# A change to a kernel

A Trainium2 kernel in Tile for eight cores. Each change is traced through the code before it is run; then its result is given, and at the end why.

## The inputs

From the reference program:

~~~python
kernel_name = 'mk_vit_tower_d1_tok_img1024_r4_9f3988'
~~~

The reference program's inputs, by name, type and shape, before any split over the cores:

~~~text
x: bfloat16 [4, 512, 256, 4]
L0_tok_weight: bfloat16 [256, 4]
L0_tok_weighted_sum: bfloat16 [256, 256]
L0_attn_W_qkv: bfloat16 [256, 768]
L0_attn_b_qkv: bfloat16 [768]
L0_attn_W_proj: bfloat16 [256, 256]
L0_attn_b_proj: bfloat16 [256]
L0_ffn_Wr: bfloat16 [256, 8]
L0_ffn_br: bfloat16 [8]
L0_ffn_W1: bfloat16 [8, 256, 1024]
L0_ffn_b1: bfloat16 [8, 1024]
L0_ffn_W2: bfloat16 [8, 1024, 256]
L0_ffn_b2: bfloat16 [8, 256]
~~~

## The kernel

This version passes the check below.

~~~python
import contextlib
import numpy as np
import ml_dtypes
from concourse import mybir
import concourse.bass as bass
from concourse.kernels.custom_comms import mesh
F = mybir.dt.float32
B = mybir.dt.bfloat16
I32 = mybir.dt.int32
AF = mybir.ActivationFunctionType
OP = mybir.AluOpType
AX = mybir.AxisListType
GROUPS = [list(range(8))]
BF = ml_dtypes.bfloat16
def input_shard_spec():
    return {"x": (("core_a", "core_b"), None, None, None)}
def _slopes():
    s = np.array([2.0 ** (-0.5 * (i + 1)) for i in range(16)], np.float32)
    return s.astype(BF).astype(np.float32)
def _constants():
    sl = _slopes()
    iloc = np.arange(256, dtype=np.float32)
    qc = np.zeros((2, 128, 4, 256), np.float32)
    kc = np.zeros((128, 4, 512), np.float32)
    for h in range(16):
        t, r = h // 4, 32 * (h % 4)
        for par in range(2):
            qc[par, r + 16, t, 128:] = sl[h]
            qc[par, r + 17, t, 128:] = -iloc[128:]
            qc[par, r + 18, t, :] = par * sl[h]
            qc[par, r + 19, t, :] = -iloc * par
        kc[r + 16, t, 0:128] = iloc[:128]
        kc[r + 17, t, 0:128] = sl[h]
        kc[r + 18, t, 256:] = iloc - 256
        kc[r + 19, t, 256:] = sl[h]
    p = np.arange(128)
    tri = np.minimum(p[None, :] - p[:, None], 0).astype(np.float32)
    slopes = np.array([2.0 ** (-0.5 * (i + 1)) for i in range(16)])
    decay = np.exp(slopes[None, :, None] * np.minimum(p[:, None, None] - p[None, None, :], 0)).astype(np.float32)
    eye = np.eye(128, dtype=np.float32)
    upper = (p[:, None] < p[None, :]).astype(np.float32)
    iota1 = np.broadcast_to(np.arange(1, 257, dtype=np.float32), (128, 256))
    misc = np.concatenate([eye, tri, upper, iota1], axis=1)
    pmask = np.zeros((8, 128, 8), np.float32)
    for r in range(8):
        pmask[r, :, :r] = 1.0
    onehot = np.zeros((8, 8, 256), np.float32)
    for e in range(8):
        onehot[e, e, :] = 1.0
    return qc, kc, decay, misc, pmask, onehot
def kernel(tc, ins, outs):
    nc = tc.nc
    qc_np, kc_np, se_np, misc_np, pmask_np, oh_np = _constants()
    qc_d = nc.inline_tensor(qc_np.astype(BF), name="c_qc")
    kc_d = nc.inline_tensor(kc_np.astype(BF), name="c_kc")
    se_d = nc.inline_tensor(se_np.astype(BF), name="c_se")
    misc_d = nc.inline_tensor(misc_np.astype(BF), name="c_misc")
    pmask_d = nc.inline_tensor(pmask_np, name="c_pmask")
    oh_d = nc.inline_tensor(oh_np.astype(BF), name="c_oh")
    xin = ins["x"][:, :, :, :].rearrange("b t i d -> (b t) (i d)")
    with (
        tc.tile_pool(name="sb", bufs=1) as sb,
        tc.tile_pool(name="wk", bufs=2) as wk,
        nc.allow_non_contiguous_dma(reason="small bias vectors"),
        contextlib.ExitStack() as phase,
    ):
        pbig = phase.enter_context(tc.tile_pool(name="pbig", bufs=2, space=bass.MemoryType.PSUM))
        psm = phase.enter_context(tc.tile_pool(name="psm", bufs=2, space=bass.MemoryType.PSUM))
        pacc = phase.enter_context(tc.tile_pool(name="pacc", bufs=2, space=bass.MemoryType.PSUM))
        def big(shape, dt=F):
            return pbig.tile(shape, dt, name="big", tag="big")
        def sm(shape, dt=F):
            return psm.tile(shape, dt, name="sm", tag="sm")
        def acc(shape, dt=F):
            return pacc.tile(shape, dt, name="acc", tag="acc")
        ET = mybir.EngineType
        pid = nc.sync.partition_id()
        half = pid % 2
        identt = sb.tile([128, 128], B, name="identt")
        wsb = sb.tile([128, 2, 256], B, name="wsb")
        wsm = sb.tile([128, 2, 4], B, name="wsm")
        xs = [sb.tile([128, 2, 1024], B, name=f"x{hf}") for hf in range(2)]
        wqkv = sb.tile([128, 2, 768], B, name="wqkv")
        qc = sb.tile([128, 4, 256], B, name="qc")
        kc = sb.tile([128, 4, 512], B, name="kc")
        decay = sb.tile([128, 16, 128], B, name="decay")
        misc = sb.tile([128, 640], B, name="misc")
        bv = sb.tile([128, 2], B, name="bv")
        wproj = sb.tile([128, 2, 256], B, name="wproj")
        bproj = sb.tile([1, 256], B, name="bproj")
        br = sb.tile([128, 8], B, name="br")
        wr = sb.tile([128, 2, 8], B, name="wr")
        pmask = sb.tile([128, 8], F, name="pmask")
        b1p = sb.tile([128, 1024], B, name="b1p")
        b2p = sb.tile([128, 256], B, name="b2p")
        ohp = sb.tile([128, 8, 256], B, name="ohp")
        w1 = [sb.tile([128, 2, 1024], B, name=f"w1_{e}") for e in range(8)]
        w2 = [sb.tile([128, 8, 256], B, name=f"w2_{e}") for e in range(8)]
        bqkv = ins["L0_attn_b_qkv"]
        junk = sb.tile([128, 512], B, name="junk")
        brow = sb.tile([1, 2, 16, 32], B, name="brow")
        quarter = sb.tile([1, 2], B, name="quarter")
        nc.vector.memset(junk[:], 0.0)
        nc.vector.memset(brow[:], 0.0)
        nc.vector.memset(quarter[:, 0:1], 0.25)
        nc.vector.memset(quarter[:, 1:2], 1.0)
        wqk = sb.tile([128, 2, 2, 16, 32], B, name="wqk")
        nc.gpsimd.memset(wqk[:], 0.0)
        with tc.manual_schedule(engines={ET.SP}):
            nc.scalar.dma_start(out=identt[:], in_=misc_d[:, 0:128])
            nc.scalar.dma_start(out=wsb[:], in_=ins["L0_tok_weighted_sum"][:, :].rearrange("(b p) i -> p b i", p=128))
            nc.scalar.dma_start(out=wsm[:], in_=ins["L0_tok_weight"][:, :].rearrange("(b p) d -> p b d", p=128))
            for t in range(2):
                nc.sync.dma_start(out=xs[0][:, t, :], in_=xin[bass.ds(half * 256 + t * 128, 128), :])
            nc.sync.dma_start(out=xs[1][:], in_=xin[bass.ds((1 - half) * 256, 256), :].rearrange("(t p) f -> p t f", p=128))
            nc.scalar.dma_start(out=wqkv[:], in_=ins["L0_attn_W_qkv"][:, :].rearrange("(b p) f -> p b f", p=128))
            nc.sync.dma_start(out=qc[:], in_=qc_d[bass.ds(half, 1), :, :, :].rearrange("o p t q -> p (o t) q"))
            nc.scalar.dma_start(out=brow[:, :, :, 0:16], in_=bqkv[0:512].rearrange("(o w h d) -> o w h d", o=1, w=2, d=16))
            nc.sync.dma_start(out=kc[:], in_=kc_d[:, :, :])
            nc.sync.dma_start(out=bv[:], in_=bqkv[512:768].rearrange("(b p) -> p b", p=128))
            nc.sync.dma_start(out=decay[:], in_=se_d[:, :, :])
            nc.sync.dma_start(out=misc[:, 128:640], in_=misc_d[:, 128:640])
            nc.sync.dma_start(out=wproj[:], in_=ins["L0_attn_W_proj"][:, :].rearrange("(b p) f -> p b f", p=128))
            nc.sync.dma_start(out=bproj[:], in_=ins["L0_attn_b_proj"][:].rearrange("(o c) -> o c", o=1))
            nc.sync.dma_start(out=br[:], in_=ins["L0_ffn_br"][:].partition_broadcast(128))
            nc.sync.dma_start(out=wr[:], in_=ins["L0_ffn_Wr"][:, :].rearrange("(b p) e -> p b e", p=128))
            nc.sync.dma_start(out=pmask[:], in_=pmask_d[bass.ds(pid, 1), :, :].rearrange("o p r -> (o p) r"))
            for e in range(8):
                nc.sync.dma_start(out=w1[e][:], in_=ins["L0_ffn_W1"][e, :, :].rearrange("(k p) h -> p k h", p=128))
                nc.sync.dma_start(out=w2[e][:], in_=ins["L0_ffn_W2"][e, :, :].rearrange("(k p) h -> p k h", p=128))
        ident = identt[:]
        upper = misc[:, 256:384]
        iota1 = misc[:, 384:640]
        dg = sb.tile([128, 2, 4, 128], B, name="dg")
        wsmf = sb.tile([128, 2, 4], F, name="wsmf")
        wt_hi = sb.tile([128, 2, 4, 256], B, name="wt_hi")
        wt_lo = sb.tile([128, 2, 4, 256], B, name="wt_lo")
        va = sb.tile([128, 4, 16, 17], B, name="va")
        mhalf = sb.tile([128, 2], F, name="mhalf")
        bqkf = sb.tile([128, 2, 4], F, name="bqkf")
        hnT = sb.tile([128, 2, 512], B, name="hnT")
        hres = sb.tile([128, 2, 256], F, name="hres")
        qa = sb.tile([128, 4, 256], B, name="qa")
        ka = sb.tile([128, 4, 512], B, name="ka")
        wflat = wqk[:].rearrange("p c w h d -> p c w (h d)")
        wbb = sb.tile([128, 2, 128], B, name="wbb")
        oT = [sb.tile([128, 2, 256], B, name=f"oT{i}") for i in range(2)]
        osb = [sb.tile([128, 2, 256], B, name=f"osb{i}") for i in range(2)]
        eye2 = sb.tile([128, 2, 256], B, name="eye2")
        ones = sb.tile([128, 128], B, name="ones")
        avg = sb.tile([128, 128], B, name="avg")
        identf = sb.tile([128, 128], F, name="identf")
        wrc = sb.tile([128, 2, 8], F, name="wrc")
        wrs = sb.tile([128, 2, 2, 8], B, name="wrs")
        wpT = sb.tile([128, 2, 256], B, name="wpT")
        wpr = sb.tile([128, 2, 8], F, name="wpr")
        wprs = sb.tile([128, 2, 2, 8], B, name="wprs")
        hrT = sb.tile([128, 2, 256], F, name="hrT")
        def token_weights(ib, ob, ps):
            nc.tensor.matmul(ps, wsb[:, ob, ib * 128:(ib + 1) * 128], dg[:, ob], start=True, stop=True)
            return wt_hi[:, ib, :, ob * 128:(ob + 1) * 128], wt_lo[:, ib, :, ob * 128:(ob + 1) * 128]
        xT = {}
        def turn_x(hf, t, copy):
            xp = (sm if hf == 0 else acc)([128, 8, 128], B)
            for ib in range(2):
                for d in range(4):
                    src = xs[hf][:, t, :].rearrange("p (b i d) -> p b i d", b=2, d=4)[:, ib, :, d]
                    nc.tensor.transpose(xp[:, ib * 4 + d, :], src, ident)
            xT[hf, t] = sb.tile([128, 8, 128], B, name=f"xT{hf}{t}")
            copy(xT[hf, t][:], xp[:])
        hps, hns = {}, {}
        stat = {}
        def tokens(hf, t, pool):
            hp = pool([128, 256])
            hps[hf, t] = hp
            for c in range(8):
                nc.tensor.matmul(hp[:], xT[hf, t][:, c, :], wt_hi[:, c // 4, c % 4, :], start=(c == 0), stop=(c == 7), skip_group_check=True)
        def moments(hf, t):
            hp = hps[hf, t]
            st = wk.tile([128, 6], F, name="st")
            mv = wk.tile([128, 2], F, name="mv")
            rstd = wk.tile([128, 1], F, name="rstd")
            nc.vector.bn_stats(st[:], hp[:])
            nc.vector.bn_aggr(mv[:], st[:])
            nc.vector.tensor_scalar(rstd[:], mv[:, 1:2], 1e-5, None, op0=OP.add)
            nc.gpsimd.tensor_tensor(rstd[:], rstd[:], mhalf[:, 0:1], op=OP.pow)
            stat[hf, t] = mv, rstd
        def normal(hf, t):
            hp, (mv, rstd) = hps[hf, t], stat[hf, t]
            hn = wk.tile([128, 256], B, name="hn")
            nc.vector.tensor_scalar(hn[:], hp[:], mv[:, 0:1], rstd[:], op0=OP.subtract, op1=OP.mult)
            hns[hf, t] = hn
        def turn_h(hf, t):
            tp = (big if hf == 0 else sm)([128, 2, 128], B)
            for cb in range(2):
                nc.tensor.transpose(tp[:, cb, :], hns[hf, t][:, cb * 128:(cb + 1) * 128], ident)
            c0 = hf * 256 + t * 128
            nc.vector.tensor_copy(hnT[:, :, c0:c0 + 128], tp[:])
        def queries(t, pool=sm):
            ps = pool([128, 256])
            for cb in range(2):
                nc.tensor.matmul(ps[:], wflat[:, cb, 0, t * 128:(t + 1) * 128], hnT[:, cb, 0:256], start=(cb == 0), stop=(cb == 1))
            nc.vector.scalar_tensor_tensor(qa[:, t, :], ps[:], bqkf[:, 0, t:t + 1], qc[:, t, :], op0=OP.add, op1=OP.add)
        def keys(hf, t, pool=sm):
            ps = pool([128, 256])
            cs = slice(hf * 256, hf * 256 + 256)
            for cb in range(2):
                nc.tensor.matmul(ps[:], wflat[:, cb, 1, t * 128:(t + 1) * 128], hnT[:, cb, cs], start=(cb == 0), stop=(cb == 1))
            nc.vector.scalar_tensor_tensor(ka[:, t, cs], ps[:], bqkf[:, 1, t:t + 1], kc[:, t, cs], op0=OP.add, op1=OP.add)
        def values(hf):
            ps = sm([128, 2, 256])
            for t in range(2):
                for cb in range(2):
                    c0 = hf * 256 + t * 128
                    nc.tensor.matmul(ps[:, t, :], hnT[:, cb, c0:c0 + 128], wqkv[:, cb, 512:768], start=(cb == 0), stop=(cb == 1))
            nc.scalar.copy(va[:, hf * 2:hf * 2 + 2, :, 0:16], ps[:].rearrange("p t (h d) -> p t h d", d=16))
        pv = []
        pts = {}
        def router_weights():
            ps = sm([128, 8])
            for cb in range(2):
                nc.tensor.matmul(ps[:], avg[:], wr[:, cb, :], start=(cb == 0), stop=(cb == 1))
            for cb in range(2):
                nc.vector.tensor_tensor(wrc[:, cb, :], wr[:, cb, :], ps[:], op=OP.subtract)
            nc.vector.tensor_copy(wrs[:, :, 0, :], wrc[:])
            nc.vector.tensor_tensor(wrs[:, :, 1, :], wrc[:], wrs[:, :, 0, :], op=OP.subtract)
            tp = sm([128, 2, 256], B)
            for a in range(2):
                for b in range(2):
                    nc.tensor.transpose(tp[:, b, a * 128:(a + 1) * 128], wproj[:, a, b * 128:(b + 1) * 128], ident)
            nc.vector.tensor_copy(wpT[:], tp[:])
        def router_fold():
            ps = sm([128, 2, 8])
            for a in range(2):
                for b in range(2):
                    for i in range(2):
                        nc.tensor.matmul(ps[:, a, :], wpT[:, b, a * 128:(a + 1) * 128], wrs[:, b, i, :], start=(b == 0 and i == 0), stop=(b == 1 and i == 1))
            nc.vector.tensor_copy(wpr[:], ps[:])
            nc.vector.tensor_copy(wprs[:, :, 0, :], wpr[:])
            nc.vector.tensor_tensor(wprs[:, :, 1, :], wpr[:], wprs[:, :, 0, :], op=OP.subtract)
        def residual(t):
            hp = hps[0, t]
            for c in range(8):
                nc.tensor.matmul(hp[:], xT[0, t][:, c, :], wt_lo[:, c // 4, c % 4, :], start=False, stop=False, skip_group_check=True)
            for cb in range(2):
                nc.tensor.matmul(hp[:], bv[:, cb:cb + 1].to_broadcast([128, 128]), wproj[:, cb, :], start=False, stop=False, skip_group_check=True)
            nc.tensor.matmul(hp[:], ones[0:1, :], bproj[:], start=False, stop=True, skip_group_check=True)
            nc.scalar.copy(hres[:, t, :], hp[:])
        def residual_turn():
            for cb in range(2):
                tp = sm([128, 2, 128])
                for q in range(2):
                    nc.tensor.transpose(tp[:, q, :], hres[:, q, cb * 128:(cb + 1) * 128], identf[:])
                nc.vector.tensor_copy(hrT[:, cb, :], tp[:].rearrange("p q t -> p (q t)"))
        def scores(hf, pair):
            t, g = pair // 2, (pair % 2) * 2
            pt = sb.tile([128, 2, 2, 256], B, name=f"pt{hf}{pair}", tag="pt", bufs=6)
            ps = big([128, 2, 2, 256])
            for k in range(2):
                for a in range(2):
                    r = 32 * (g + a)
                    nc.tensor.matmul(ps[:, a, k, :], ka[r:r + 32, t, (hf * 2 + k) * 128:(hf * 2 + k + 1) * 128], qa[r:r + 32, t, :], start=True, stop=True, tile_position=(r, 0))
            nc.scalar.activation(pt[:], ps[:], AF.Exp)
            pts[hf, pair] = pt
        def fade(pair):
                pt = pts[0, pair]
                dgl = pt[:].rearrange("p a k (s q) -> p a (k s) q", q=128)[:, :, 0::3, :]
                nc.gpsimd.tensor_tensor(dgl, dgl, decay[:, pair * 2:pair * 2 + 2, :].unsqueeze(2).to_broadcast([128, 2, 2, 128]), op=OP.mult)
        def weighted(hf, pair):
            pt = pts[hf, pair]
            for a in range(2):
                h = pair * 2 + a
                for q in range(2):
                    for k in range(2):
                        if len(pv) < 2:
                            pv.append(acc([128, 16, 17]))
                        nc.tensor.matmul(pv[q][:, h, :], pt[:, a, k, q * 128:(q + 1) * 128], va[:, hf * 2 + k, h, :], start=(hf == 0 and h == 0 and k == 0), stop=(hf == 1 and k == 1), skip_group_check=True)
        with tc.manual_schedule(engines={ET.PE, ET.DVE, ET.Activation, ET.Pool}):
            wu = big([128, 512])
            for i in range(9):
                nc.tensor.matmul(wu[:], junk[:, 0:128], junk[:], start=True, stop=True)
            nc.gpsimd.memset(mhalf[:], -0.5)
            nc.vector.tensor_copy(wsmf[:], wsm[:])
            for ob in range(2):
                for d in range(4):
                    if ob == 1 and d >= 2:
                        nc.gpsimd.tensor_scalar(dg[:, ob, d, :], ident, wsmf[:, ob, d:d + 1], 0.0, op0=OP.mult, op1=OP.add)
                    else:
                        nc.vector.tensor_scalar(dg[:, ob, d, :], ident, wsmf[:, ob, d:d + 1], None, op0=OP.mult)
            lows = []
            for ob in range(2):
                for ib in range(2):
                    ps = (big, acc)[ob]([128, 512])
                    hi, lo = token_weights(ib, ob, ps[:])
                    if ib == 0:
                        nc.scalar.copy(hi, ps[:])
                    else:
                        nc.vector.tensor_copy(hi, ps[:])
                    lows.append((lo, ps, hi))
            turn_x(0, 0, nc.vector.tensor_copy)
            turn_x(0, 1, nc.scalar.copy)
            for lo, ps, hi in lows[2:]:
                nc.vector.tensor_tensor(lo, ps[:], hi, op=OP.subtract)
            nc.gpsimd.memset(va[:, :, :, 16:17], 1.0)
            for cb in range(2):
                nc.gpsimd.tensor_scalar(wqk[:, cb, 0, :, 0:16], wqkv[:, cb, 0:256].rearrange("p (h d) -> p h d", d=16), 0.25, 0.0, op0=OP.mult, op1=OP.add)
                nc.gpsimd.tensor_copy(wqk[:, cb, 1, :, 0:16], wqkv[:, cb, 256:512].rearrange("p (h d) -> p h d", d=16))
            nc.gpsimd.memset(ones[:], 1.0)
            tokens(0, 0, sm)
            moments(0, 0)
            bp = acc([128, 2, 4])
            for w_ in range(2):
                for t in range(4):
                    nc.tensor.matmul(bp[:, w_, t:t + 1], brow[:, w_, t * 4:(t + 1) * 4, :], quarter[:, w_:w_ + 1], start=True, stop=True)
            nc.scalar.copy(bqkf[:], bp[:])
            tokens(0, 1, sm)
            turn_x(1, 0, nc.scalar.copy)
            turn_x(1, 1, nc.scalar.copy)
            moments(0, 1)
            normal(0, 0)
            nc.vector.tensor_tensor(lows[0][0], lows[0][1][:], lows[0][2], op=OP.subtract)
            normal(0, 1)
            nc.vector.tensor_tensor(lows[1][0], lows[1][1][:], lows[1][2], op=OP.subtract)
            nc.gpsimd.memset(avg[:], 1.0 / 256.0)
            nc.gpsimd.tensor_copy(identf[:], ident)
            nc.gpsimd.memset(wbb[:], 0.0)
            nc.gpsimd.memset(eye2[:], 0.0)
            for i in range(2):
                nc.gpsimd.tensor_copy(eye2[:, i, i * 128:(i + 1) * 128], ident)
                nc.gpsimd.memset(oT[i][:], 0.0)
                nc.gpsimd.memset(osb[i][:], 0.0)
            nc.gpsimd.memset(b1p[:], 0.0)
            nc.gpsimd.memset(b2p[:], 0.0)
            nc.gpsimd.memset(ohp[:], 0.0)
            nc.sync.dma_start(out=b1p[0:8, :], in_=ins["L0_ffn_b1"][:, :])
            nc.sync.dma_start(out=b2p[0:8, :], in_=ins["L0_ffn_b2"][:, :])
            nc.sync.dma_start(out=ohp[0:8, :, :], in_=oh_d[:, :, :])
            turn_h(0, 0)
            tokens(1, 0, acc)
            turn_h(0, 1)
            queries(0, big)
            keys(0, 0, big)
            scores(0, 0)
            moments(1, 0)
            scores(0, 1)
            residual(0)
            residual(1)
            queries(1)
            keys(0, 1)
            tokens(1, 1, acc)
            values(0)
            normal(1, 0)
            moments(1, 1)
            queries(2)
            keys(0, 2)
            scores(0, 2)
            normal(1, 1)
            fade(0)
            turn_h(1, 0)
            scores(0, 3)
            fade(1)
            queries(3)
            keys(0, 3)
            turn_h(1, 1)
            weighted(0, 0)
            scores(0, 4)
            fade(2)
            keys(1, 0)
            weighted(0, 1)
            scores(0, 5)
            fade(3)
            values(1)
            weighted(0, 2)
            scores(0, 6)
            fade(4)
            keys(1, 1)
            weighted(0, 3)
            scores(0, 7)
            fade(5)
            keys(1, 2)
            weighted(0, 4)
            scores(1, 0)
            fade(6)
            keys(1, 3)
            weighted(0, 5)
            scores(1, 1)
            fade(7)
            weighted(0, 6)
            scores(1, 2)
            weighted(1, 0)
            router_weights()
            scores(1, 3)
            weighted(0, 7)
            weighted(1, 1)
            scores(1, 4)
            weighted(1, 2)
            router_fold()
            scores(1, 5)
            weighted(1, 3)
            residual_turn()
            scores(1, 6)
            weighted(1, 4)
            scores(1, 7)
            weighted(1, 5)
            weighted(1, 6)
            weighted(1, 7)
        h2 = sb.tile([128, 2, 256], F, name="h2")
        xnb = sb.tile([128, 2, 256], B, name="xnb")
        st2 = sb.tile([128, 2, 6], F, name="st2")
        mv2 = sb.tile([128, 2, 2], F, name="mv2")
        rstd2 = sb.tile([128, 2], F, name="rstd2")
        lg = sb.tile([128, 2, 8], F, name="lg")
        rs = sb.tile([128, 2, 16], F, name="rs")
        y = sb.tile([128, 2, 256], B, name="y")
        yT = [sb.tile([128, 2, 128], B, name=f"yT{q}") for q in range(2)]
        okm = sb.tile([128, 32], F, name="okm")
        okc = sb.tile([128, 1], F, name="okc")
        okb = sb.tile([128, 1], B, name="okb")
        bad = sb.tile([1, 4], I32, name="bad")
        pp = [None, None]
        def project():
            for q in range(2):
                nc.vector.reciprocal(rs[:, q, :], pv[q][:, :, 16])
                nc.vector.tensor_tensor(y[:, q, :].rearrange("p (h d) -> p h d", d=16), pv[q][:, :, 0:16], rs[:, q, :].unsqueeze(2).to_broadcast([128, 16, 16]), op=OP.mult)
                tp = big([128, 2, 128], B)
                for cb in range(2):
                    nc.tensor.transpose(tp[:, cb, :], y[:, q, cb * 128:(cb + 1) * 128], ident)
                if q == 0:
                    nc.scalar.copy(yT[q][:], tp[:])
                else:
                    nc.vector.tensor_copy(yT[q][:], tp[:])
            for q in range(2):
                for cb in range(2):
                    nc.tensor.matmul(pp[q][:], yT[q][:, cb, :], wproj[:, cb, :], start=(cb == 0), stop=(cb == 1))
        def exact_attention():
            for h in range(16):
                t, r = h // 4, 32 * (h % 4)
                for q in range(2):
                    ps = big([128, 512])
                    nc.tensor.matmul(ps[:], qa[r:r + 32, t, q * 128:(q + 1) * 128], ka[r:r + 32, t, :], start=True, stop=True, tile_position=(r, 0))
                    dia = ps[:, q * 128:(q + 1) * 128]
                    nc.vector.scalar_tensor_tensor(dia, misc[:, 128:256], 2.0 ** (-0.5 * (h + 1)), dia, op0=OP.mult, op1=OP.add)
                    mx = wk.tile([128, 1], F, name="mx")
                    nc.vector.reduce_max(mx[:], ps[:], axis=AX.X)
                    nc.vector.tensor_scalar(mx[:], mx[:], -1.0, None, op0=OP.mult)
                    pe = sb.tile([128, 512], B, name="pe", tag="pt", bufs=6)
                    nc.scalar.activation(pe[:], ps[:], AF.Exp, bias=mx[:])
                    tp = big([128, 4, 128], B)
                    for k in range(4):
                        nc.tensor.transpose(tp[:, k, :], pe[:, k * 128:(k + 1) * 128], ident)
                    pq = sb.tile([128, 4, 128], B, name="pq", tag="pt", bufs=6)
                    nc.vector.tensor_copy(pq[:], tp[:])
                    for k in range(4):
                        nc.tensor.matmul(pv[q][:, h, :], pq[:, k, :], va[:, k, h, :], start=(k == 0), stop=(k == 3))
        ET = mybir.EngineType
        with tc.manual_schedule(engines={ET.PE, ET.DVE, ET.Activation, ET.Pool}):
            lp = sm([128, 3, 8])
            for q in range(2):
                pp[q] = (sm, acc)[0]([128, 256]) if q == 0 else big([128, 256])
            project()
            nc.vector.tensor_scalar(okm[:], rs[:].rearrange("p q h -> p (q h)"), 1e-15, None, op0=OP.is_ge)
            nc.vector.scalar_tensor_tensor(okm[:], rs[:].rearrange("p q h -> p (q h)"), 1e15, okm[:], op0=OP.is_le, op1=OP.mult, accum_out=okc[:])
            nc.vector.tensor_copy(okb[:], okc[:])
            nc.tensor.matmul(lp[:, 2, 0:1], ones[:], okb[:], start=True, stop=True)
            nc.vector.tensor_scalar(bad[:, 0:1], lp[0:1, 2, 0:1], 4095.5, None, op0=OP.is_lt)
        flag = nc.values_load(bad[0:1, 0:1], min_val=0, max_val=1, skip_runtime_bounds_check_because="a comparison gives 0 or 1")
        with tc.If(flag > 0):
            exact_attention()
            project()
        with tc.manual_schedule(engines={ET.PE, ET.DVE, ET.Activation, ET.Pool}):
            for q in range(2):
                for cb in range(2):
                    nc.tensor.matmul(lp[:, q, :], hrT[:, cb, q * 128:(q + 1) * 128], wrc[:, cb, :], start=(cb == 0), stop=False)
                for cb in range(2):
                    for i in range(2):
                        nc.tensor.matmul(lp[:, q, :], yT[q][:, cb, :], wprs[:, cb, i, :], start=False, stop=(cb == 1 and i == 1))
            for q in range(2):
                nc.vector.tensor_tensor(h2[:, q, :], pp[q][:], hres[:, q, :], op=OP.add)
                nc.vector.bn_stats(st2[:, q, :], h2[:, q, :])
            for q in range(2):
                nc.vector.bn_aggr(mv2[:, q, :], st2[:, q, :])
            nc.vector.tensor_scalar(rstd2[:], mv2[:, :, 1], 1e-5, None, op0=OP.add)
            nc.gpsimd.tensor_tensor(rstd2[:], rstd2[:], mhalf[:, 0:2], op=OP.pow)
            for q in range(2):
                nc.vector.scalar_tensor_tensor(lg[:, q, :], lp[:, q, :], rstd2[:, q:q + 1], br[:], op0=OP.mult, op1=OP.add)
        top = sb.tile([128, 2, 8], F, name="top")
        ntop = sb.tile([128, 2], F, name="ntop")
        ex = sb.tile([128, 2, 8], F, name="ex")
        sel = sb.tile([128, 2, 8], B, name="sel")
        wts = sb.tile([128, 2, 8], F, name="wts")
        wsum = sb.tile([128, 2], F, name="wsum")
        for q in range(2):
            nc.vector.max(top[:, q, :], lg[:, q, :])
            nc.vector.tensor_scalar(sel[:, q, :], lg[:, q, :], top[:, q, 1:2], None, op0=OP.is_ge)
        for q in range(2):
            nc.vector.tensor_scalar(xnb[:, q, :], h2[:, q, :], mv2[:, q, 0:1], rstd2[:, q:q + 1], op0=OP.subtract, op1=OP.mult)
        nc.vector.tensor_scalar(ntop[:], top[:, :, 0], -1.0, None, op0=OP.mult)
        for q in range(2):
            nc.scalar.activation(ex[:, q, :], lg[:, q, :], AF.Exp, bias=ntop[:, q:q + 1])
        rk = sm([128, 3, 8])
        nc.tensor.matmul(rk[:, 0, :], upper, sel[:, 0, :], start=True, stop=True)
        nc.tensor.matmul(rk[:, 1, :], ones[:], sel[:, 0, :], start=True, stop=False)
        nc.tensor.matmul(rk[:, 1, :], upper, sel[:, 1, :], start=False, stop=True)
        nc.tensor.matmul(rk[:, 2, :], ones[:], sel[:, 0, :], start=True, stop=False)
        nc.tensor.matmul(rk[:, 2, :], ones[:], sel[:, 1, :], start=False, stop=True)
        rank1 = sb.tile([128, 2, 8], F, name="rank1")
        cnt = sb.tile([128, 8], F, name="cnt")
        cnti = sb.tile([1, 16], I32, name="cnti")
        big2 = sb.tile([1, 8], F, name="big2")
        nc.vector.tensor_scalar(cnti[:, 0:8], rk[0:1, 2, :], 1.0, None, op0=OP.max)
        nc.vector.tensor_scalar(big2[:], rk[0:1, 2, :], 128.0, 255.0, op0=OP.is_gt, op1=OP.mult)
        nc.vector.tensor_scalar(cnti[:, 8:16], big2[:], 1.0, None, op0=OP.add)
        nc.vector.tensor_copy(cnt[:], rk[:, 2, :])
        nc.vector.scalar_tensor_tensor(rank1[:], rk[:, 0:2, :], 1.0, sel[:], op0=OP.add, op1=OP.mult)
        cnt_all = sb.tile([128, 8, 8], F, name="cnt_all")
        mesh.tile_mesh_allgather_device(tc, cnt_all[:], cnt[:], "R p f -> S p R f", replica_groups=GROUPS)
        warm = sb.tile([1, 1], F, name="warm")
        nc.scalar.activation(warm[:], ex[0:1, 1, 0:1], AF.Gelu)
        phase.close()
        for q in range(2):
            nc.vector.scalar_tensor_tensor(wts[:, q, :], ex[:, q, :], 1.0, sel[:, q, :], op0=OP.mult, op1=OP.mult, accum_out=wsum[:, q:q + 1])
        nc.vector.reciprocal(wsum[:], wsum[:])
        nc.vector.tensor_tensor(wts[:], wts[:], wsum[:].unsqueeze(2).to_broadcast([128, 2, 8]), op=OP.mult)
        pm = phase.enter_context(tc.tile_pool(name="pm", bufs=1, space=bass.MemoryType.PSUM, reuse_waits="tile"))
        regs = {}
        for name, eng, et in (("pe", nc.tensor, ET.PE), ("act", nc.scalar, ET.Activation), ("dve", nc.vector, ET.DVE)):
            k = 8 if name == "act" else 16
            _, vals = nc.values_load_multi_w_load_instructions(cnti[0:1, 0:k], engines=[et], min_val=1, max_val=256, skip_runtime_bounds_check_because="counts of 256 tokens, raised to at least 1")
            r = [eng.shape_register(e) for e in range(k)]
            for e in range(0, 8, 4):
                if name == "pe":
                    eng.move_shape(r[e:e + 4], [[(1, vals[i])] for i in range(e, e + 4)])
                else:
                    eng.move_shape(r[e:e + 4], [[(1, vals[i]), (256, 2)] for i in range(e, e + 4)])
                if name != "act":
                    eng.move_shape(r[8 + e:12 + e], [[(1, vals[8 + i])] for i in range(e, e + 4)])
            regs[name] = r
        pn, an, dn = regs["pe"], regs["act"], regs["dve"]
        wb = sb.tile([128, 2, 128], F, name="wb")
        S = sb.tile([128, 8, 2, 256], B, name="S")
        SW = sb.tile([128, 8, 2, 256], B, name="SW")
        ST = sb.tile([128, 8, 3, 128], B, name="ST")
        xgs = [sb.tile([128, 2, 256], B, name=f"xgs{i}") for i in range(2)]
        gT = [sb.tile([128, 8, 256], B, name=f"gT{i}") for i in range(2)]
        def select(e):
            for t in range(2):
                nc.vector.tensor_scalar(S[:, e, t, :], iota1, rank1[:, t, e:e + 1], None, op0=OP.is_equal)
        def weigh(e):
            for t in range(2):
                nc.vector.tensor_scalar(SW[:, e, t, :], S[:, e, t, :], wb[:, t, e:e + 1], None, op0=OP.mult)
        select(0)
        select(1)
        tmp = sb.tile([128, 8, 8], F, name="tmp")
        base = sb.tile([128, 8], F, name="base")
        nc.vector.tensor_tensor(tmp[:], cnt_all[:].rearrange("p r e -> p e r"), pmask[:].unsqueeze(1).to_broadcast([128, 8, 8]), op=OP.mult)
        nc.vector.reduce_sum(base[:], tmp[:], axis=AX.X)
        gr = sb.tile([128, 2, 8], F, name="gr")
        nc.vector.tensor_tensor(gr[:], rank1[:], base[:].unsqueeze(1).to_broadcast([128, 2, 8]), op=OP.add)
        nc.vector.scalar_tensor_tensor(wb[:, :, 0:8], gr[:], 512.0, wts[:], op0=OP.is_le, op1=OP.mult)
        nc.gpsimd.tensor_copy(wbb[:, :, 0:8], wb[:, :, 0:8])
        fin = pm.tile([128, 2, 256], F, name="fin")
        state = {}
        def gather(e):
            xg = pm.tile([128, 2, 256], F, name="xg", tag="xg")
            for cb in range(2):
                for t in range(2):
                    nc.tensor.matmul(xg[:, cb, :].shape_from_register(pn[e]), xnb[:, t, cb * 128:(cb + 1) * 128], S[:, e, t, :].shape_from_register(pn[e]), start=(t == 0), stop=(t == 1))
            nc.vector.tensor_copy(xgs[e % 2][:].shape_from_register(dn[e]), xg[:].shape_from_register(dn[e]))
        def first(e):
            for u in range(4):
                hp = pm.tile([128, 2, 256], F, name="hp", tag="hp", bufs=3)
                for k in range(2):
                    hb = u * 2 + k
                    o = hp[:, k, :].shape_from_register(pn[e])
                    nc.tensor.matmul(o, b1p[:, hb * 128:(hb + 1) * 128], ohp[:, e, :].shape_from_register(pn[e]), start=True, stop=False)
                    for cb in range(2):
                        nc.tensor.matmul(o, w1[e][:, cb, hb * 128:(hb + 1) * 128], xgs[e % 2][:, cb, :].shape_from_register(pn[e]), start=False, stop=(cb == 1))
                nc.scalar.activation(gT[e % 2][:, u * 2:(u + 1) * 2, :].shape_from_register(an[e]), hp[:].shape_from_register(an[e]), AF.Gelu)
        def flip(e):
            sp = pm.tile([128, 3, 128], B, name="sp", tag="sp")
            for i, (t, s) in enumerate(((0, 0), (1, 0), (1, 1))):
                nc.tensor.transpose(sp[:, i, :], SW[:, e, t, s * 128:(s + 1) * 128], ident)
            nc.scalar.copy(ST[:, e], sp[:])
        def second(e):
            op_ = pm.tile([128, 2, 256], F, name="op", tag="op")
            for cb in range(2):
                for hb in range(8):
                    nc.tensor.matmul(op_[:, cb, :].shape_from_register(pn[e]), w2[e][:, hb, cb * 128:(cb + 1) * 128], gT[e % 2][:, hb, :].shape_from_register(pn[e]), start=(hb == 0), stop=(hb == 7))
            nc.vector.tensor_copy(oT[e % 2][:].shape_from_register(dn[e]), op_[:].shape_from_register(dn[e]))
        def turn(e):
            tr = pm.tile([128, 2, 256], F, name="tr", tag="tr")
            o_ = oT[e % 2]
            for cb in range(2):
                nc.tensor.matmul(tr[:, 0, cb * 128:(cb + 1) * 128], o_[:, cb, 0:128], ident, start=True, stop=True)
            for cb in range(2):
                nc.tensor.matmul(tr[:, 1, :].shape_from_register(pn[8 + e]), o_[:, cb, 128:256], eye2[:, cb, :].shape_from_register(pn[8 + e]), start=(cb == 0), stop=(cb == 1))
            nc.vector.tensor_copy(osb[e % 2][:, 0, :], tr[:, 0, :])
            nc.vector.tensor_copy(osb[e % 2][:, 1, :].shape_from_register(dn[8 + e]), tr[:, 1, :].shape_from_register(dn[8 + e]))
        def combine(e):
            os_ = osb[e % 2]
            nc.tensor.matmul(fin[:, 0, :], ST[:, e, 0, :], os_[:, 0, :], start=(e == 0), stop=False, skip_group_check=True)
            nc.tensor.matmul(fin[:, 1, :], ST[:, e, 1, :], os_[:, 0, :], start=False, stop=False, skip_group_check=True)
            nc.tensor.matmul(fin[:, 1, :].shape_from_register(pn[8 + e]), ST[:, e, 2, :], os_[:, 1, :].shape_from_register(pn[8 + e]), start=False, stop=(e == 7), skip_group_check=True)
        wTp = sb.tile([128, 2, 128], B, name="wTp")
        with tc.manual_schedule(engines={ET.PE, ET.DVE}):
            gather(0)
            for i in range(10):
                if i < 8:
                    first(i)
                if i < 6:
                    select(i + 2)
                if 1 <= i < 9:
                    weigh(i - 1)
                if i < 7:
                    gather(i + 1)
                if i >= 2:
                    turn(i - 2)
                if 1 <= i < 9:
                    second(i - 1)
                if 1 <= i < 9:
                    flip(i - 1)
                if i >= 2:
                    combine(i - 2)
                if i == 4:
                    tp = pm.tile([128, 2, 128], B, name="sp", tag="sp")
                    for t in range(2):
                        nc.tensor.transpose(tp[:, t, :], wbb[:, t, :], ident)
                    nc.scalar.copy(wTp[:], tp[:])
                if i == 5:
                    for t in range(2):
                        nc.tensor.matmul(fin[:, t, :], wTp[:, t, :], b2p[:], start=False, stop=False, skip_group_check=True)
        res = sb.tile([128, 2, 256], B, name="res")
        nc.vector.tensor_tensor(res[:], fin[:], h2[:], op=OP.add)
        every = sb.tile([128, 8, 512], B, name="every")
        mesh.tile_mesh_allgather_device(tc, every[:], res[:].rearrange("p t c -> p (t c)"), "R p f -> S p R f", replica_groups=GROUPS)
        nc.sync.dma_start(
            out=outs[0][:, :, :].rearrange("b t c -> (b t) c").rearrange("(r t p) c -> p (r t) c", t=2, p=128),
            in_=every[:].rearrange("p r (t c) -> p (r t) c", t=2),
        )
~~~

## The check

Each version is built for the chip and then run in the instruction-level simulator with its race detector on. The run must end, and the outputs must be finite and agree with the reference within bounds. A version can fail by a data race, a semaphore race, a deadlock, NaN or inf, wrong values, a read of memory that it has not written, or a refusal by the build. The simulator fills memory that was never written with NaN and refuses most reads of bytes that still belong to an earlier tile. Tile gives a tile its slot at its first write; tiles of one tag take their slots in the order in which the code first writes them, while other ready work may be reordered; a deadlock over slots is found when the kernel is built. The race detector takes semaphore waits and drains, with what follows from them, as order. Queue order serves between TensorE's matmuls and transposes, except in the row-tile case below; on another engine it does not order a compute instruction's write after an earlier compute instruction's read, whatever the distance. It also counts as data races, when nothing orders them, two engines on one PSUM bank and 32-partition quadrant, reads included; two matmuls from different row tiles of one tiling mode into one bank and quadrant; and two Pool instructions in which different Q7 cores both read or both write the same 16 partitions, the cores being counted from each operand's start partition. A wait on an engine's compute instruction covers its earlier compute instructions. Most reads of SBUF or PSUM bytes last written under another tensor's name are refused, padding included.

## Change 1, to the kernel above

~~~diff
--- before.py
+++ after.py
@@ -156,6 +156,7 @@
         wpr = sb.tile([128, 2, 8], F, name="wpr")
         wprs = sb.tile([128, 2, 2, 8], B, name="wprs")
         hrT = sb.tile([128, 2, 256], F, name="hrT")
+        lres = sb.tile([128, 2, 8], F, name="lres")
         def token_weights(ib, ob, ps):
             nc.tensor.matmul(ps, wsb[:, ob, ib * 128:(ib + 1) * 128], dg[:, ob], start=True, stop=True)
             return wt_hi[:, ib, :, ob * 128:(ob + 1) * 128], wt_lo[:, ib, :, ob * 128:(ob + 1) * 128]
@@ -252,6 +253,12 @@
                 for q in range(2):
                     nc.tensor.transpose(tp[:, q, :], hres[:, q, cb * 128:(cb + 1) * 128], identf[:])
                 nc.vector.tensor_copy(hrT[:, cb, :], tp[:].rearrange("p q t -> p (q t)"))
+        def residual_logits():
+            ps = sm([128, 2, 8])
+            for q in range(2):
+                for cb in range(2):
+                    nc.tensor.matmul(ps[:, q, :], hrT[:, cb, q * 128:(q + 1) * 128], wrc[:, cb, :], start=(cb == 0), stop=(cb == 1))
+            nc.vector.tensor_copy(lres[:], ps[:])
         def scores(hf, pair):
             t, g = pair // 2, (pair % 2) * 2
             pt = sb.tile([128, 2, 2, 256], B, name=f"pt{hf}{pair}", tag="pt", bufs=6)
@@ -402,6 +409,7 @@
             weighted(1, 4)
             scores(1, 7)
             weighted(1, 5)
+            residual_logits()
             weighted(1, 6)
             weighted(1, 7)
         h2 = sb.tile([128, 2, 256], F, name="h2")
@@ -410,6 +418,7 @@
         mv2 = sb.tile([128, 2, 2], F, name="mv2")
         rstd2 = sb.tile([128, 2], F, name="rstd2")
         lg = sb.tile([128, 2, 8], F, name="lg")
+        lgc = sb.tile([128, 2, 8], F, name="lgc")
         rs = sb.tile([128, 2, 16], F, name="rs")
         y = sb.tile([128, 2, 256], B, name="y")
         yT = [sb.tile([128, 2, 128], B, name=f"yT{q}") for q in range(2)]
@@ -418,10 +427,14 @@
         okb = sb.tile([128, 1], B, name="okb")
         bad = sb.tile([1, 4], I32, name="bad")
         pp = [None, None]
-        def project():
+        def project(check):
             for q in range(2):
                 nc.vector.reciprocal(rs[:, q, :], pv[q][:, :, 16])
                 nc.vector.tensor_tensor(y[:, q, :].rearrange("p (h d) -> p h d", d=16), pv[q][:, :, 0:16], rs[:, q, :].unsqueeze(2).to_broadcast([128, 16, 16]), op=OP.mult)
+            if check:
+                nc.vector.tensor_scalar(okm[:], rs[:].rearrange("p q h -> p (q h)"), 1e-15, None, op0=OP.is_ge)
+                nc.vector.scalar_tensor_tensor(okm[:], rs[:].rearrange("p q h -> p (q h)"), 1e15, okm[:], op0=OP.is_le, op1=OP.mult, accum_out=okc[:])
+            for q in range(2):
                 tp = big([128, 2, 128], B)
                 for cb in range(2):
                     nc.tensor.transpose(tp[:, cb, :], y[:, q, cb * 128:(cb + 1) * 128], ident)
@@ -429,9 +442,27 @@
                     nc.scalar.copy(yT[q][:], tp[:])
                 else:
                     nc.vector.tensor_copy(yT[q][:], tp[:])
+            if check:
+                nc.vector.tensor_copy(okb[:], okc[:])
             for q in range(2):
                 for cb in range(2):
                     nc.tensor.matmul(pp[q][:], yT[q][:, cb, :], wproj[:, cb, :], start=(cb == 0), stop=(cb == 1))
+            if check:
+                nc.tensor.matmul(okp[:], ones[:], okb[:], start=True, stop=True)
+            for q in range(2):
+                for cb in range(2):
+                    for i in range(2):
+                        nc.tensor.matmul(lp[:, q, :], yT[q][:, cb, :], wprs[:, cb, i, :], start=(cb == 0 and i == 0), stop=(cb == 1 and i == 1))
+            for q in range(2):
+                nc.vector.tensor_tensor(h2[:, q, :], pp[q][:], hres[:, q, :], op=OP.add)
+                nc.vector.bn_stats(st2[:, q, :], h2[:, q, :])
+                if q == 0 and check:
+                    nc.vector.tensor_scalar(bad[:, 0:1], okp[0:1, :], 4095.5, None, op0=OP.is_lt)
+            for q in range(2):
+                nc.vector.bn_aggr(mv2[:, q, :], st2[:, q, :])
+            nc.vector.tensor_scalar(rstd2[:], mv2[:, :, 1], 1e-5, None, op0=OP.add)
+            nc.vector.tensor_tensor(lgc[:], lp[:], lres[:], op=OP.add)
+            nc.gpsimd.tensor_tensor(rstd2[:], rstd2[:], mhalf[:, 0:2], op=OP.pow)
         def exact_attention():
             for h in range(16):
                 t, r = h // 4, 32 * (h % 4)
@@ -452,37 +483,19 @@
                     nc.vector.tensor_copy(pq[:], tp[:])
                     for k in range(4):
                         nc.tensor.matmul(pv[q][:, h, :], pq[:, k, :], va[:, k, h, :], start=(k == 0), stop=(k == 3))
-        ET = mybir.EngineType
         with tc.manual_schedule(engines={ET.PE, ET.DVE, ET.Activation, ET.Pool}):
-            lp = sm([128, 3, 8])
-            for q in range(2):
-                pp[q] = (sm, acc)[0]([128, 256]) if q == 0 else big([128, 256])
-            project()
-            nc.vector.tensor_scalar(okm[:], rs[:].rearrange("p q h -> p (q h)"), 1e-15, None, op0=OP.is_ge)
-            nc.vector.scalar_tensor_tensor(okm[:], rs[:].rearrange("p q h -> p (q h)"), 1e15, okm[:], op0=OP.is_le, op1=OP.mult, accum_out=okc[:])
-            nc.vector.tensor_copy(okb[:], okc[:])
-            nc.tensor.matmul(lp[:, 2, 0:1], ones[:], okb[:], start=True, stop=True)
-            nc.vector.tensor_scalar(bad[:, 0:1], lp[0:1, 2, 0:1], 4095.5, None, op0=OP.is_lt)
+            lp = sm([128, 2, 8])
+            pp[0] = sm([128, 256])
+            pp[1] = big([128, 256])
+            okp = acc([128, 1])
+            project(True)
         flag = nc.values_load(bad[0:1, 0:1], min_val=0, max_val=1, skip_runtime_bounds_check_because="a comparison gives 0 or 1")
         with tc.If(flag > 0):
             exact_attention()
-            project()
+            project(False)
         with tc.manual_schedule(engines={ET.PE, ET.DVE, ET.Activation, ET.Pool}):
             for q in range(2):
-                for cb in range(2):
-                    nc.tensor.matmul(lp[:, q, :], hrT[:, cb, q * 128:(q + 1) * 128], wrc[:, cb, :], start=(cb == 0), stop=False)
-                for cb in range(2):
-                    for i in range(2):
-                        nc.tensor.matmul(lp[:, q, :], yT[q][:, cb, :], wprs[:, cb, i, :], start=False, stop=(cb == 1 and i == 1))
-            for q in range(2):
-                nc.vector.tensor_tensor(h2[:, q, :], pp[q][:], hres[:, q, :], op=OP.add)
-                nc.vector.bn_stats(st2[:, q, :], h2[:, q, :])
-            for q in range(2):
-                nc.vector.bn_aggr(mv2[:, q, :], st2[:, q, :])
-            nc.vector.tensor_scalar(rstd2[:], mv2[:, :, 1], 1e-5, None, op0=OP.add)
-            nc.gpsimd.tensor_tensor(rstd2[:], rstd2[:], mhalf[:, 0:2], op=OP.pow)
-            for q in range(2):
-                nc.vector.scalar_tensor_tensor(lg[:, q, :], lp[:, q, :], rstd2[:, q:q + 1], br[:], op0=OP.mult, op1=OP.add)
+                nc.vector.scalar_tensor_tensor(lg[:, q, :], lgc[:, q, :], rstd2[:, q:q + 1], br[:], op0=OP.mult, op1=OP.add)
         top = sb.tile([128, 2, 8], F, name="top")
         ntop = sb.tile([128, 2], F, name="ntop")
         ex = sb.tile([128, 2, 8], F, name="ex")
~~~

### Trace

1. The hunks, in order.
 - `lres`, SBUF fp32 [128, 2, 8], 64 bytes per partition.
 - `residual_logits()`: one `sm` PSUM tile [128, 2, 8], four matmuls from `hrT` and `wrc`, a Vector copy to `lres`.
 - Its call, between `weighted(1, 5)` and `weighted(1, 6)`.
 - `lgc`, SBUF fp32, 64 bytes per partition.
 - `project(check)`: takes in the range test on `rs`, the `okb` copy, the matmul into `okp`, the `lp` matmuls, `h2`, `bn_stats`, `bad`, `bn_aggr`, `rstd2` and `lgc`.
 - The block in front of the flag: `lp` shrinks from [128, 3, 8] to [128, 2, 8], `okp = acc([128, 1])` is new in tag `acc`, and `project(True)` is called.
 - The If calls `project(False)`. The block after it keeps only the `lg` lines, which read `lgc`.
 - The second `ET = mybir.EngineType` goes; the first assignment still serves.

2. PSUM layout. The largest `big` tile is [128, 2, 2, 256] fp32: 1024 × 4 = 4096 bytes, two 2 KiB banks, so two slots take four banks. `psm` takes two banks and `pacc` takes two. Together that is eight, the whole of PSUM by the Trainium skill's PSUM page. Every wait for a slot in these pools is therefore a wait on one of exactly two holders.

3. `residual_logits`. `hrT` is written for cb = 0 and 1 by `residual_turn()`, which is called after `weighted(1, 3)` and so earlier. `wrc` is written by `router_weights()`, earlier still. Each q closes its own group: start at cb = 0, stop at cb = 1. The q = 1 start clears the bits of q = 0's columns in the same bank, but that group is already complete and its data stays. The operands are fp32 in SBUF, as in the removed `lp` matmuls. The Vector engine may read PSUM and write `lres` in SBUF. The first write of `lres` precedes its read in `lgc`. This closes.

4. `sm` slots. After `residual_logits` the `sm` tiles are `pp[0]` and `lp`, one each of the two slots. In `project(True)` the `pp[0]` matmuls come before the `lp` matmuls, so `pp[0]` is first written before `lp` although `lp` is declared first. Each can take a slot as the `residual_turn` and `residual_logits` tiles release. Inside the If no further `sm` tile is asked for: `exact_attention` uses `big` only, and `project(False)` reuses the same `lp` and `pp[0]`. `rk = sm(...)` comes after the If, when the last readers of `lp` and `pp[0]` (the `lgc` and `h2` lines) have been issued. This closes.

5. `big` slots. In `project(True)` the `tp` tiles of q = 0 and q = 1 are written first, then `pp[1]` takes one slot as they are evacuated. `pp[1]` stays live through `project(False)`, which leaves one slot inside the If. In `exact_attention`, `ps` is read last by the `AF.Exp` activation before `tp` is written, and `tp` is read by the copy to `pq` before the next `ps`. One slot carries that chain. In `project(False)`, `tp` of q = 0 is copied to `yT[0]` before `tp` of q = 1 is written. No cycle here.

6. `acc` slots, where the change adds a tile. Who holds the two slots when `okp` is first written? The lines are `pv.append(acc([128, 16, 17]))` until `len(pv)` is 2, so the last two `acc` tiles before this point are `pv[0]` and `pv[1]`, one slot each (272 × 4 = 1088 bytes, one bank each). Earlier `acc` tiles (two token weights, two `xT` turns, `bp`, two `tokens(1, t)`) come ahead of them in the tag's order and end their use before or as `pv` begins. So `okp` is the tile directly after `pv[0]` and `pv[1]`, and its write needs one of them released.

7. When does `pv[0]` release? A release depends on all accessors of the tile. In `project(True)` the reads are `nc.vector.reciprocal(rs[:, q, :], pv[q][:, :, 16])` and the `y` product. If those were the last, `okp` could follow them. They are not: `exact_attention` writes `nc.tensor.matmul(pv[q][:, h, :], pq[:, k, :], va[:, k, h, :], ...)` for q = 0 and 1, and `project(False)` reads `pv[q]` again. These are the same two handles in the list; no new `acc` tile replaces them. Both `pv` tiles therefore stay live to the end of the If.

8. What does the If wait for? `flag = nc.values_load(bad[0:1, 0:1], ...)` needs `bad`, which is written by `nc.vector.tensor_scalar(bad[:, 0:1], okp[0:1, :], 4095.5, None, op0=OP.is_lt)`, which reads `okp`. `okp` is written by `nc.tensor.matmul(okp[:], ones[:], okb[:], ...)`, which needs an `acc` slot. The chain is: `okp` slot ← release of `pv[0]` or `pv[1]` ← accesses in the If ← `flag` ← `bad` ← `okp`. That is a closed cycle.

9. Could another arrangement break it? The If is scheduled as one discrete unit, so its `pv` accesses cannot move in front of the flag. That the branch is normally not taken at run time does not matter, because slots are assigned when the kernel is built and the accessors inside the If are traced either way. `okp` cannot be given its slot before `pv` either: its write depends on `okb`, hence on `okc`, `rs` and the finished `pv`, and it comes later in the tag's written order. Besides, the block sits in a `manual_schedule` that names PE, so the later PE instructions queue behind the waiting `okp` matmul.

10. The former version as a cross-check. There the sum went to `lp[:, 2, 0:1]`, a column of an `sm` tile, and no `acc` tile was requested after `pv`. The cycle in step 8 had no first link then; the third column of `lp` is what the shrink in the diff took away.

11. The remaining places. `okm` is written and then read with `accum_out=okc`, and `okb` follows, all on the Vector engine, where Tile sets the waits. `lgc` adds PSUM `lp` to SBUF `lres`, so only one input is in PSUM. `rstd2` goes through `pow` on GpSimd with SBUF operands only, as that engine requires. In `project(False)` the `lp` starts re-clear a bank whose groups are restarted whole: q = 0 completes before q = 1 starts. `lp` no longer adds the residual part in PSUM; `lgc` adds it once from `lres`, so the sum is the same up to rounding. Nothing else here would fail.

12. Weighing. The certain fault is the slot cycle over tag `acc`: `bufs=2`, both slots held by `pv[0]` and `pv[1]` past the If, and a third tile that must be written before the If can be entered. No schedule avoids it, and deadlocks over slots are found when the kernel is built, ahead of any value or race. The forecast is a deadlock.

Verdict before the run: it deadlocks (chance of passing: 3 in 100).

### Result

The version deadlocked.

~~~text
concourse.bass_interp.DeadlockException: Deadlock detected!
Tile acc_815 (needed by I-835, InstMatmult from kernel.py::451) is waiting for a slot of tag 'acc' (without tag= or offset=, a tile's tag is its name) of pool 'pacc' (bufs=2); all of that tag's slots are held by acc_513, acc_515.
If the tiles on a line above must be live at the same time, raise bufs= for their tag or give some of them another tag.
Core 0, ins I-836, InstMatmult from kernel.py::455 deadlocked waiting for instruction I-835, InstMatmult from kernel.py::451 to start in instruction I-836
Core 0, ins I-837, InstMatmult from kernel.py::455 deadlocked waiting for instruction I-836, InstMatmult from kernel.py::455 to start in instruction I-837
Core 0, ins I-838, InstMatmult from kernel.py::455 deadlocked waiting for instruction I-837, InstMatmult from kernel.py::455 to start in instruction I-838
Core 0, ins I-843, InstMatmult from kernel.py::455 deadlocked waiting for instruction I-839, InstMatmult from kernels/tile_own_a
~~~

## Trying a fix

Steps 6 to 8 of the trace found this fault. The message's `acc_815`, needed by I-835 at line 451, is `okp`; the two holders `acc_513` and `acc_515` are `pv[0]` and `pv[1]`, and the `lp` matmuls at line 455 queue behind it. The remaining message is cut off.

~~~diff
--- before.py
+++ after.py
@@ -449,5 +449,5 @@
                     nc.tensor.matmul(pp[q][:], yT[q][:, cb, :], wproj[:, cb, :], start=(cb == 0), stop=(cb == 1))
             if check:
-                nc.tensor.matmul(okp[:], ones[:], okb[:], start=True, stop=True)
+                nc.tensor.matmul(lp[:, 2, 0:1], ones[:], okb[:], start=True, stop=True)
             for q in range(2):
                 for cb in range(2):
@@ -458,9 +458,9 @@
                 nc.vector.bn_stats(st2[:, q, :], h2[:, q, :])
                 if q == 0 and check:
-                    nc.vector.tensor_scalar(bad[:, 0:1], okp[0:1, :], 4095.5, None, op0=OP.is_lt)
+                    nc.vector.tensor_scalar(bad[:, 0:1], lp[0:1, 2, 0:1], 4095.5, None, op0=OP.is_lt)
             for q in range(2):
                 nc.vector.bn_aggr(mv2[:, q, :], st2[:, q, :])
             nc.vector.tensor_scalar(rstd2[:], mv2[:, :, 1], 1e-5, None, op0=OP.add)
-            nc.vector.tensor_tensor(lgc[:], lp[:], lres[:], op=OP.add)
+            nc.vector.tensor_tensor(lgc[:], lp[:, 0:2, :], lres[:], op=OP.add)
             nc.gpsimd.tensor_tensor(rstd2[:], rstd2[:], mhalf[:, 0:2], op=OP.pow)
         def exact_attention():
@@ -485,8 +485,7 @@
                         nc.tensor.matmul(pv[q][:, h, :], pq[:, k, :], va[:, k, h, :], start=(k == 0), stop=(k == 3))
         with tc.manual_schedule(engines={ET.PE, ET.DVE, ET.Activation, ET.Pool}):
-            lp = sm([128, 2, 8])
+            lp = sm([128, 3, 8])
             pp[0] = sm([128, 256])
             pp[1] = big([128, 256])
-            okp = acc([128, 1])
             project(True)
         flag = nc.values_load(bad[0:1, 0:1], min_val=0, max_val=1, skip_runtime_bounds_check_because="a comparison gives 0 or 1")
~~~

The check sum moves into a third row of `lp`, so no `acc` tile is requested after `pv`. The `sm` tag still holds just `pp[0]` and `lp`, which takes 96 bytes of one bank. The later `lp` starts clear bits but leave the finished sum's data for `bad`. `lgc` reads only the first two rows. The risk left is a race or order fault in the enlarged `project` that the build's deadlock hid. Chance of passing: 88 in 100.

The patched version passed the check.

The run confirms that the build now finds slots for every tile and that the enlarged `project` passes the race checks and value bounds; the patched version was not run on a chip. The patch cures the fault. It gives up the separate bank for the check sum: the read for `bad` shares `lp`'s bank, so it is also ordered after the `lp` matmuls in front of it. The printed code shows no other place to mend.

## Why change 1 failed

The deciding rule comes from the check's text: a tile takes its slot at its first write, and a deadlock over slots is found when the kernel is built. An arm of a `tc.If` is traced whichever way the flag would fall, so its accesses keep a tile's slot held. Before the change, the third row of `lp`, an `sm` tile, held the check sum and protected these lines.

On a chip. The build stops while the instructions are being ordered, so no program exists and nothing reaches a chip.

The trace in hindsight. The forecast of a deadlock was right, and steps 6 to 8 decided it. The message also bears out step 9's queue of PE matmuls behind the waiting one. Recounted, 16 × 17 × 4 = 1088 bytes for each `pv` tile, seven `acc` tiles ahead of them, and 4 + 2 + 2 = 8 banks agree with steps 2 and 6. The pass of the patched version bears out steps 3 and 11 over `lres` and `lgc`, whose lines stay but for the slice `lp[:, 0:2, :]`. It also bears out step 5: the build found no ring over the lone `big` slot inside the If. Nothing shown says whether the run took the If's arm, so the values of the `lp` groups restarted in `project(False)` are not settled by it.

To carry over. When a change gives a new PSUM tile to a tag whose slots are held by tiles used again inside a later `tc.If`, check whether that If must wait for the new tile's first write, for example through its condition, through data that its body uses or through an engine whose written order is kept.
